# A change to a kernel

A Trainium2 kernel in Tile for eight cores. Each change is traced through the code before it is run; then its result is given, and at the end why.

## The inputs

From the reference program:

~~~python
kernel_name = 'mk_adaln_d1_jaxref_r8_1b26e7'
~~~

The reference program's inputs, by name, type and shape, before any split over the cores:

~~~text
L0_attn_x: bfloat16 [8, 1024, 128]
L0_attn_ln1_w: bfloat16 [6, 128]
L0_attn_ln1_b: bfloat16 [6, 128]
L0_attn_wq: bfloat16 [6, 128, 128]
L0_attn_wk: bfloat16 [6, 128, 128]
L0_attn_wv: bfloat16 [6, 128, 128]
L0_attn_wo: bfloat16 [6, 128, 128]
L0_attn_bo: bfloat16 [6, 128]
L0_attn_ln2_w: bfloat16 [6, 128]
L0_attn_ln2_b: bfloat16 [6, 128]
L0_attn_w1: bfloat16 [6, 128, 512]
L0_attn_w2: bfloat16 [6, 512, 128]
L0_ffn_w_gate: bfloat16 [352, 128]
L0_ffn_w_up: bfloat16 [352, 128]
L0_ffn_w_down: bfloat16 [128, 352]
L0_c: bfloat16 [8, 128]
L0_wmod: bfloat16 [128, 768]
~~~

## The kernel

This version passes the check below.

~~~python
from types import SimpleNamespace
import numpy as np
from concourse import mybir
F32 = mybir.dt.float32
F16 = mybir.dt.float16
BF16 = mybir.dt.bfloat16
I32 = mybir.dt.int32
F32R = mybir.dt.float32r
I16 = mybir.dt.int16
AF = mybir.ActivationFunctionType
OP = mybir.AluOpType
AX = mybir.AxisListType
ALL = ("core_a", "core_b", "hbm")
DEPTH = 6
LN_EPS = 1e-5
CHUNKS = ((0, 2), (2, 2), (4, 2), (6, 2))
STAGGER = 4000
X0_V = (0,)
NORM_V = (1, 4)
GLU_V = ()
WARM = 12
HX_G = (0, 1, 4)
GX_G = (1, 3, 4)
GM_G = (1, 4)
NB_G = (0, 1)
LIMIT = 66.0
def input_shard_spec():
    return {"L0_attn_x": (ALL, None, None), "L0_c": (ALL, None)}
def _consts():
    ident = np.eye(128, dtype=np.float32)
    mask = np.kron(np.eye(8, dtype=np.float32), np.ones((16, 16), np.float32))
    c32 = np.concatenate([ident, mask], axis=1)
    cen = ident - np.float32(1.0 / 128.0)
    c16 = np.concatenate([ident, cen], axis=1).astype(np.float16)
    return c32, c16
def kernel(tc, ins, outs):
    nc = tc.nc
    V, S, G, T = nc.vector, nc.scalar, nc.gpsimd, nc.tensor
    ET = mybir.EngineType
    out = outs[0]
    x_in, c_in = ins["L0_attn_x"], ins["L0_c"]
    c32_np, c16_np = _consts()
    c32_d = nc.inline_tensor(c32_np, name="c32")
    c16_d = nc.inline_tensor(c16_np, name="c16")
    with (
        tc.sbuf_pool(name="const", bufs=1) as cp,
        tc.sbuf_pool(name="work", bufs=2) as wp,
        tc.sbuf_pool(name="wq", bufs=1) as wp1,
        tc.sbuf_pool(name="small", bufs=4) as sp,
        tc.psum_pool(name="res", bufs=1) as rp,
        tc.psum_pool(name="tp", bufs=2) as tpp,
        tc.psum_pool(name="gp", bufs=1) as gpp,
        tc.psum_pool(name="mm", bufs=3) as mp,
    ):
        def mm(out_, lhsT, rhs, start=True, stop=True):
            T.matmul(out_, lhsT, rhs, start=start, stop=stop, skip_group_check=True)
        c32 = cp.tile([128, 256], F32, name="c32s")
        c16 = cp.tile([128, 256], F16, name="c16s")
        x0 = cp.tile([128, 8, 128], BF16, name="x0")
        rows = cp.tile([30, 128], BF16, name="rows")
        wqkv = cp.tile([128, DEPTH, 3, 128], BF16, name="wqkv")
        wo_b = cp.tile([128, DEPTH, 128], BF16, name="wo_b")
        w1 = cp.tile([128, DEPTH, 512], BF16, name="w1")
        w2 = cp.tile([128, DEPTH, 4, 128], BF16, name="w2")
        wmod = cp.tile([128, 768], BF16, name="wmod")
        wf_b = cp.tile([128, 1120], BF16, name="wf_b")
        xv = x_in[0].rearrange("(p j) d -> p j d", p=128)
        crow = cp.tile([1, 128], BF16, name="crow")
        def lw(n, l0, l1):
            return ins["L0_attn_" + n][l0:l1].rearrange("l p d -> p l d")
        S.dma_start(out=crow[:], in_=c_in[:, :])
        S.dma_start(out=wmod[:, 0:256], in_=ins["L0_wmod"][:, 0:256])
        S.preload_act_table_set("natural_log_exp_and_others")
        S.dma_start(out=c16[:], in_=c16_d[:, :])
        S.dma_start(out=wmod[:, 256:768], in_=ins["L0_wmod"][:, 256:768])
        for i, n in enumerate(("ln1_w", "ln1_b", "ln2_w", "ln2_b", "bo")):
            G.dma_start(out=rows[6 * i:6 * i + 6, :], in_=ins["L0_attn_" + n][:, :])
        nc.sync.dma_start(out=x0[:, 0:4], in_=xv[:, 0:4])
        nc.sync.dma_start(out=x0[:, 4:8], in_=xv[:, 4:8])
        nc.sync.dma_start(out=c32[:], in_=c32_d[:, :])
        for i, n in ((1, "wk"), (0, "wq"), (2, "wv")):
            nc.sync.dma_start(out=wqkv[:, :, i], in_=lw(n, 0, 6))
        for l0, l1 in ((0, 1), (1, 6)):
            nc.sync.dma_start(out=w1[:, l0:l1], in_=lw("w1", l0, l1))
            nc.sync.dma_start(out=w2[:, l0:l1], in_=ins["L0_attn_w2"][l0:l1].rearrange("l (c p) d -> p l c d", p=128))
            if l0 == 0:
                nc.sync.dma_start(out=wo_b[:], in_=lw("wo", 0, 6))
        for i, n in enumerate(("w_gate", "w_up")):
            w = ins["L0_ffn_" + n]
            G.memset(wf_b[96:128, 384 * i + 256:384 * i + 384], 0.0)
            nc.sync.dma_start(out=wf_b[:, 384 * i:384 * i + 256].rearrange("p (c d) -> p c d", c=2),
                              in_=w[0:256, :].rearrange("(c p) d -> p c d", p=128))
            nc.sync.dma_start(out=wf_b[0:96, 384 * i + 256:384 * i + 384], in_=w[256:352, :])
        nc.sync.dma_start(out=wf_b[:, 768:1120], in_=ins["L0_ffn_w_down"][:, :])
        id32, mask = c32[:, 0:128], c32[:, 128:256]
        id16, cen = c16[:, 0:128], c16[:, 128:256]
        eps = cp.tile([128, 1], F32, name="eps")
        V.memset(eps[:], LN_EPS)
        ones_r = cp.tile([128, 128], F32, name="ones_r")
        V.memset(ones_r[:], 1.0)
        ones_b = cp.tile([128, 1], BF16, name="ones_b")
        V.memset(ones_b[:], 1.0)
        onesb2 = cp.tile([128, 128], BF16, name="onesb2")
        V.memset(onesb2[:], 1.0)
        rows16 = cp.tile([30, 128], F32, name="rows16")
        vec = cp.tile([128, 31], F32, name="vec")
        vecb = cp.tile([128, 31], BF16, name="vecb")
        idb = cp.tile([128, 128], BF16, name="idb")
        mask_r = cp.tile([128, 128], F32R, name="mask_r")
        cen_r = cp.tile([128, 128], F32R, name="cen_r")
        wo = cp.tile([128, DEPTH, 128], F32R, name="wo")
        w99 = cp.tile([128, DEPTH], F32, name="w99")
        bias = cp.tile([128, DEPTH, 6], F32, name="bias")
        wqk = cp.tile([128, DEPTH, 2, 128], F16, name="wqk")
        wv = cp.tile([128, DEPTH, 128], F32R, name="wv")
        w1f = cp.tile([128, DEPTH, 512], F16, name="w1f")
        w12 = cp.tile([128, DEPTH, 128], F16, name="w12")
        cc = cp.tile([128, DEPTH, 128], F32, name="cc")
        fb = cp.tile([128, DEPTH, 128], BF16, name="fb")
        def prep(l):
            t = {}
            def pool_a():
                t["sa"] = wp.tile([128, 384], F32R, name="sa")
                G.tensor_scalar(t["sa"][:], wqkv[:, l].rearrange("p a b -> p (a b)"), vec[:, 1 + l:2 + l], 1.0, OP.mult, OP.mult)
                t["bob"] = wp.tile([128, 128], BF16, name="bob")
                G.tensor_copy(t["bob"][:], vecb[:, 25 + l:26 + l].to_broadcast([128, 128]))
            def pool_b():
                t["s1"] = wp.tile([128, 512], F16, name="s1")
                G.tensor_scalar(t["s1"][:], w1[:, l], w99[:, l:l + 1], 1.0, OP.mult, OP.mult)
            def qkv_mm():
                t["pa"] = ps = mp.tile([128, 512], F32, tag="mm", name="pa")
                mm(ps[:, 0:384], cen_r[:], t["sa"][:])
                mm(ps[:, 384:385], wqkv[:, l, 0], vecb[:, 7 + l:8 + l])
                mm(ps[:, 385:386], wqkv[:, l, 2], vecb[:, 7 + l:8 + l])
                for c in range(4):
                    mm(ps[:, 386 + c:387 + c], w1[:, l, 128 * c:128 * c + 128], vecb[:, 19 + l:20 + l])
            def qk_ev():
                S.copy(wqk[:, l].rearrange("p a b -> p (a b)"), t["pa"][:, 0:256])
            def v_ev():
                ps = t["pa"]
                S.copy(bias[:, l], ps[:, 384:390])
                S.copy(wv[:, l], ps[:, 256:384])
                G.tensor_scalar(bias[:, l, 2:6], bias[:, l, 2:6], 0.99, 1.0, OP.mult, OP.mult)
                t["bv"] = wp.tile([128, 128], F32R, name="bv")
                G.tensor_copy(t["bv"][:], bias[:, l, 1:2].to_broadcast([128, 128]))
                t["cb"] = wp.tile([128, 4, 128], F16, name="cb")
                G.tensor_copy(t["cb"][:], bias[:, l, 2:6].unsqueeze(2).to_broadcast([128, 4, 128]))
            def w1_mm():
                t["pb"] = mp.tile([128, 512], F32, tag="mm", name="pb")
                mm(t["pb"][:], cen, t["s1"][:])
            def w1_ev():
                S.copy(w1f[:, l], t["pb"][:])
            def w1t_mm():
                t["pc"] = mp.tile([128, 1024], F16, tag="mm", name="pc")
                for c in range(4):
                    T.transpose(t["pc"][:, 128 * c:128 * c + 128], w1f[:, l, 128 * c:128 * c + 128], id16)
            def w1t_ev():
                t["w1T"] = wp.tile([128, 512], F16, name="w1T")
                S.copy(t["w1T"][:], t["pc"][:, 0:512])
            def w2_mm():
                t["pd"] = ps = gpp.tile([128, 512], F32, tag="g", name="pd")
                for c in range(4):
                    mm(ps[:, 0:128], t["w1T"][:, 128 * c:128 * c + 128], w2[:, l, c], c == 0, c == 3)
                for c in range(4):
                    mm(ps[:, 128:256], t["cb"][:, c], w2[:, l, c], c == 0, c == 3)
                mm(ps[:, 256:384], t["bv"][:], wo[:, l], True, False)
                mm(ps[:, 256:384], t["bob"][:], idb[:], False, True)
            def cc_ev():
                V.tensor_scalar(cc[:, l], t["pd"][:, 256:384], 0.125, None, OP.mult)
            def w12_ev():
                V.tensor_scalar(w12[:, l], t["pd"][:, 0:128], 0.01 / 0.99, None, OP.mult)
            def fb_ev():
                V.tensor_scalar(fb[:, l], t["pd"][:, 128:256], 0.01 / 0.99 / 128, None, OP.mult)
            def everything():
                for f in (pool_a, pool_b, qkv_mm, qk_ev, v_ev, w1_mm, w1_ev, w1t_mm, w1t_ev, w2_mm, cc_ev, w12_ev, fb_ev):
                    f()
            return SimpleNamespace(**{k: v for k, v in locals().items() if callable(v)})
        def moments(src, n):
            st = sp.tile([128, n, 6], F32, name="st")
            mv = sp.tile([128, n, 2], F32, name="mv")
            for j in range(n):
                V.bn_stats(st[:, j], src(j))
            for j in range(n):
                V.bn_aggr(mv[:, j], st[:, j])
            return mv
        def stats(src, n):
            mv = moments(src, n)
            return mv, rstd(mv, n)
        def rstd(mv, n):
            lnv = sp.tile([128, n], F32, name="lnv")
            S.activation(lnv[:], mv[:, :, 1], AF.Ln, bias=eps[:, 0:1])
            r = sp.tile([128, n], F32, name="r")
            S.activation(r[:], lnv[:], AF.Exp, scale=-0.5)
            return r
        def norm_act(dst, src, mv, r, n):
            nmr = sp.tile([128, n], F32, name="nmr")
            V.scalar_tensor_tensor(nmr[:], mv[:, :, 0], -1.0, r[:], OP.mult, OP.mult)
            for j in range(n):
                S.activation(dst(j), src(j), AF.Identity, bias=nmr[:, j:j + 1], scale=r[:, j:j + 1])
        res = [rp.tile([128, 4, 128], F32, name=f"res{h}") for h in range(2)]
        mod = cp.tile([128, 6, 128], F32, name="mod")
        sgb = cp.tile([128, 128], F16, name="sgb")
        hx = cp.tile([128, 8, 128], F32, name="hx")
        mv0, r0 = {}, {}
        def x0_stats(h):
            mv0[h] = moments(lambda j: x0[:, 4 * h + j], 4)
        def modulation():
            cps = mp.tile([128, 512], F32, tag="mm", name="cps")
            mm(cps[:, 0:1], crow[:], ones_b[0:1, :])
            V.tensor_copy(vec[:, 0:1], cps[:, 0:1])
            sg = cp.tile([128, 3], F32, name="sg")
            S.activation(sg[:, 0:1], vec[:, 0:1], AF.Exp, scale=-1.0)
            S.activation(sg[:, 1:2], sg[:, 0:1], AF.Ln, bias=1.0)
            S.activation(sg[:, 2:3], sg[:, 1:2], AF.Exp, scale=-1.0)
            return sg
        def modulation2(sg):
            V.tensor_scalar(sgb[:], ones_r[:], sg[:, 2:3], vec[:, 0:1], OP.mult, OP.mult)
            mps = mp.tile([128, 512], F32, tag="mm", name="mps")
            mm(mps[:, 0:128], sgb[:], wmod[:, 128:256])
            V.tensor_scalar(mod[:, 1], mps[:, 0:128], 1.0, None, OP.add)
            seed_sa()
        def seed_sa():
            for h in range(2):
                mm(res[h][:], sgb[:], wmod[:, 0:128].unsqueeze(1).to_broadcast([128, 4, 128]), True, True)
        def h_a(h):
            norm_act(lambda j: hx[:, 4 * h + j], lambda j: x0[:, 4 * h + j], mv0[h], r0[h], 4)
        def h_b(h):
            hb = hx[:, 4 * h:4 * h + 4]
            V.tensor_tensor(hb, hb, mod[:, 1].unsqueeze(1).to_broadcast([128, 4, 128]), OP.mult)
            V.tensor_tensor(res[h][:], res[h][:], hb, OP.add)
        def vectors():
            V.tensor_copy(rows16[:], rows[:])
            vps = gpp.tile([128, 512], F32, tag="g", name="vps")
            T.transpose(vps[:, 0:30], rows16[:], id32[0:30, 0:30])
            V.tensor_copy(vec[:, 1:31], vps[:, 0:30])
            V.tensor_copy(vecb[:, 1:31], vec[:, 1:31])
        def pool_consts():
            G.tensor_copy(cen_r[:], cen)
            G.tensor_copy(mask_r[:], mask)
            G.tensor_copy(idb[:], id16)
            G.tensor_scalar(w99[:], vec[:, 13:19], 0.99, 1.0, OP.mult, OP.mult)
        preps = [prep(l) for l in range(DEPTH)]
        class LN:
            def __init__(self, nm):
                self.nm = nm
                self.y = [wp.tile([128, 4, 128], F16, name=f"y{nm}{h}") for h in range(2)]
                self.yT = [wp.tile([128, 4, 128], F16, name=f"yT{nm}{h}") for h in range(2)]
                self.r, self.tp, self.mv = {}, {}, {}
            def src(self, p):
                return res[p // 2][:, 2 * (p % 2):2 * (p % 2) + 2]
            def st(self, p, rs=True):
                self.mv[p] = moments(lambda j: self.src(p)[:, j], 2)
                if rs:
                    self.rs(p)
            def rs(self, p):
                self.r[p] = rstd(self.mv[p], 2)
            def tt(self, p):
                y = self.y[p // 2][:, 2 * (p % 2):2 * (p % 2) + 2]
                V.tensor_tensor(y, self.src(p), self.r[p][:].unsqueeze(2).to_broadcast([128, 2, 128]), OP.mult)
                tp = tpp.tile([128, 2, 128], F16, tag="tp", name="tp" + self.nm)
                for j in range(2):
                    T.transpose(tp[:, j], y[:, j], id16)
                self.tp[p] = tp
            def ev(self, p, act):
                (S.copy if act else V.tensor_copy)(self.yT[p // 2][:, 2 * (p % 2):2 * (p % 2) + 2], self.tp[p][:])
        def warm(n):
            t = mp.tile([128, 512], F32, tag="mm", name="warm")
            for _ in range(n):
                mm(t[:], id16, w1f[:, 0])
        def attn(l, N, fill):
            ek = [wp.tile([128, 4, 128], BF16, name=f"ek{h}") for h in range(2)]
            qp, eq, sps, lns, lne, qs = {}, {}, {}, {}, {}, {}
            def k_mm(h):
                kp = mp.tile([128, 4, 128], F32, tag="mm", name="kp")
                for j in range(4):
                    mm(kp[:, j], N.yT[h][:, j], wqk[:, l, 1])
                S.activation(ek[h][:], kp[:], AF.Exp)
            def q_mm(h):
                qp[h] = mp.tile([128, 4, 128], F32, tag="mm", name="qps")
                mm(qp[h][:], wqk[:, l, 0], N.yT[h][:])
            def q_exp(h):
                eq[h] = wp.tile([128, 4, 128], F32R, name="eq")
                S.activation(eq[h][:], qp[h][:], AF.Exp, bias=bias[:, l, 0:1])
            def q_sum(h):
                sps[h] = tpp.tile([128, 512], F32, tag="tp", name="sps")
                mm(sps[h][:], mask_r[:], eq[h][:])
            def q_inv(h):
                lns[h] = wp.tile([128, 512], F32, name="lns")
                S.activation(lns[h][:], sps[h][:], AF.Ln)
                lne[h] = wp.tile([128, 4, 128], F32, name="lne")
                S.activation(lne[h][:].rearrange("p a b -> p (a b)"), lns[h][:], AF.Exp, scale=-1.0)
            def q_fin(h):
                qs[h] = wp.tile([128, 4, 128], F16, name="qs")
                V.tensor_tensor(qs[h][:], eq[h][:], lne[h][:], OP.mult)
            gt = None
            def alloc_g():
                nonlocal gt
                gt = gpp.tile([128, 512], F32, tag="g", name="gt")
            def g_mm(h):
                for j in range(4):
                    mm(gt[:, 0:128], N.y[h][:, j], ek[h][:, j], h + j == 0, h + j == 4)
                for j in range(4):
                    mm(gt[:, 128:129], ek[h][:, j], ones_b[:], False, h + j == 4)
            k_mm(0)
            q_mm(0)
            q_exp(0)
            fill("e0")
            N.ev(2, False)
            fill("e1")
            N.ev(3, False)
            fill("e2")
            k_mm(1)
            fill("k")
            q_mm(1)
            q_exp(1)
            q_sum(0)
            q_inv(0)
            alloc_g()
            g_mm(0)
            g_mm(1)
            warm(1)
            gts = wp.tile([128, 128], F32R, name="gts")
            V.tensor_copy(gts[:], gt[:, 0:128])
            rs = sp.tile([128, 1], F32, name="rsk")
            V.reciprocal(rs[:], gt[:, 128:129])
            q_sum(1)
            q_inv(1)
            mm(gt[:, 256:384], wv[:, l], gts[:])
            warm(1)
            cxs = wp.tile([128, 128], F32R, name="cxs")
            V.tensor_tensor(cxs[:], gt[:, 256:384], mask, OP.mult)
            mm(gt[:, 384:512], cxs[:], wo[:, l])
            fill("g0")
            q_fin(0)
            M = wp.tile([128, 128], F16, name="M")
            V.scalar_tensor_tensor(M[:], gt[:, 384:512], rs[:, 0:1], cc[:, l], OP.mult, OP.add)
            fill("g1")
            q_fin(1)
            for h in range(2):
                for j in range(4):
                    mm(res[h][:, j], qs[h][:, j], M[:], False, True)
            fill("g")
        def ffn(l, fill, last):
            L = LN("f")
            hp, hd = {}, {}
            def h_mm(h, c):
                hp[h, c] = gpp.tile([128, 512], F32, tag="g", name="hpg") if c == 3 else mp.tile([128, 512], F32, tag="mm", name="hp")
                mm(hp[h, c][:], w1f[:, l, 128 * c:128 * c + 128], L.yT[h][:])
            def relu(h, c, act):
                hd[h, c] = wp.tile([128, 512], F16, name="hd", bufs=4)
                b = bias[:, l, 2 + c:3 + c]
                if act:
                    S.activation(hd[h, c][:], hp[h, c][:], AF.Relu, bias=b)
                else:
                    V.tensor_scalar(hd[h, c][:], hp[h, c][:], b, 0.0, OP.add, OP.max)
            def o_mm(h, c):
                for j in range(4):
                    mm(res[h][:, j], hd[h, c][:, 128 * j:128 * j + 128], w2[:, l, c], False, True)
            def const_mm(h):
                mm(res[h][:], onesb2[:], fb[:, l].unsqueeze(1).to_broadcast([128, 4, 128]), False, True)
            def lin_mm(h):
                for j in range(4):
                    mm(res[h][:, j], L.yT[h][:, j], w12[:, l], False, True)
            L.st(0)
            L.st(1)
            L.st(2)
            warm(6)
            L.tt(0)
            L.tt(1)
            const_mm(0)
            L.ev(0, True)
            L.ev(1, True)
            L.tt(2)
            L.st(3)
            h_mm(0, 0)
            relu(0, 0, True)
            fill("p0")
            h_mm(0, 1)
            L.ev(2, False)
            L.tt(3)
            h_mm(0, 2)
            relu(0, 1, False)
            relu(0, 2, True)
            L.ev(3, False)
            lin_mm(0)
            h_mm(0, 3)
            o_mm(0, 0)
            relu(0, 3, False)
            fill("mid")
            o_mm(0, 1)
            const_mm(1)
            h_mm(1, 0)
            relu(1, 0, True)
            o_mm(0, 2)
            h_mm(1, 1)
            relu(1, 1, False)
            h_mm(1, 2)
            relu(1, 2, True)
            o_mm(0, 3)
            lin_mm(1)
            N = None if last else LN("a")
            h_mm(1, 3)
            relu(1, 3, True)
            if not last:
                N.st(0)
            o_mm(1, 0)
            if not last:
                N.st(1)
            o_mm(1, 1)
            o_mm(1, 2)
            o_mm(1, 3)
            if not last:
                fill("w")
                N.st(2)
                N.st(3)
                fill("w2")
                warm(3)
                N.tt(0)
                N.tt(1)
                N.ev(0, True)
                N.ev(1, True)
                N.tt(2)
                N.tt(3)
            return N
        sq = wp1.tile([128, DEPTH, 2, 128], BF16, name="sq")
        bound = cp.tile([128, 3 * DEPTH + 1], F32, name="bound")
        flag = cp.tile([1, 1], I32, name="flag")
        def bound_sq():
            G.tensor_tensor(sq[:], wqk[:], wqk[:], OP.mult)
        def bound_mm():
            bp = mp.tile([128, 512], F32, tag="mm", name="bp")
            for l in range(DEPTH):
                for i in range(2):
                    mm(bp[:, 2 * l + i:2 * l + i + 1], sq[:, l, i], ones_b[:])
            S.activation(bound[:, 0:12], bp[:, 0:12], AF.Ln, scale=128.0)
            S.activation(bound[:, 0:12], bound[:, 0:12], AF.Exp, scale=0.5)
            S.activation(bound[:, 12:18], bias[:, :, 0], AF.Abs)
            bq = bound[:, 0:12].rearrange("p (l i) -> p l i", i=2)[:, :, 0]
            G.tensor_tensor(bq, bq, bound[:, 12:18], OP.add)
        def bound_max():
            V.tensor_reduce(bound[:, 18:19], bound[:, 0:12], AX.X, OP.max)
            bt = mp.tile([128, 512], F32, tag="mm", name="bt")
            T.transpose(bt[0:1, 0:128], bound[:, 18:19], id32)
            V.tensor_reduce(bound[0:1, 12:13], bt[0:1, 0:128], AX.X, OP.max)
            V.tensor_scalar(flag[:], bound[0:1, 12:13], LIMIT, None, OP.is_lt)
        def true_max_layers():
            seed_sa()
            for h in range(2):
                V.tensor_tensor(res[h][:], res[h][:], hx[:, 4 * h:4 * h + 4], OP.add)
            for l in range(DEPTH):
                true_max_attn(l)
                ffn(l, lambda point: None, True)
        def true_max_attn(l):
            N = LN("a")
            for p in range(4):
                N.st(p)
                N.tt(p)
                N.ev(p, True)
            ek = [wp.tile([128, 4, 128], BF16, name=f"ek{h}") for h in range(2)]
            km = sp.tile([128, 4], F32, name="km")
            kT = []
            for h in range(2):
                kT.append(mp.tile([128, 512], F32, tag="mm", name="kT"))
                mm(kT[h][:], wqk[:, l, 1], N.yT[h][:])
                V.tensor_reduce(km[:, h:h + 1], kT[h][:], AX.X, OP.max)
            V.tensor_tensor(km[:, 2:3], km[:, 0:1], km[:, 1:2], OP.max)
            V.tensor_scalar(km[:, 3:4], km[:, 2:3], -1.0, None, OP.mult)
            for h in range(2):
                eT = wp.tile([128, 4, 128], BF16, tag="yTf0", name="eT")
                S.activation(eT[:].rearrange("p a b -> p (a b)"), kT[h][:], AF.Exp, bias=km[:, 3:4])
                tp = tpp.tile([128, 4, 128], BF16, tag="tp", name="tpk")
                for j in range(4):
                    T.transpose(tp[:, j], eT[:, j], idb[:])
                V.tensor_copy(ek[h][:], tp[:])
            gt = gpp.tile([128, 512], F32, tag="g", name="gt")
            for h in range(2):
                for j in range(4):
                    mm(gt[:, 0:128], N.y[h][:, j], ek[h][:, j], h + j == 0, h + j == 4)
                for j in range(4):
                    mm(gt[:, 128:129], ek[h][:, j], ones_b[:], False, h + j == 4)
            gts = wp.tile([128, 128], F32R, name="gts")
            V.tensor_copy(gts[:], gt[:, 0:128])
            rs = sp.tile([128, 1], F32, name="rsk")
            V.reciprocal(rs[:], gt[:, 128:129])
            mm(gt[:, 256:384], wv[:, l], gts[:])
            cxs = wp.tile([128, 128], F32R, name="cxs")
            V.tensor_tensor(cxs[:], gt[:, 256:384], mask, OP.mult)
            mm(gt[:, 384:512], cxs[:], wo[:, l])
            M = wp.tile([128, 128], F16, name="M")
            V.scalar_tensor_tensor(M[:], gt[:, 384:512], rs[:, 0:1], cc[:, l], OP.mult, OP.add)
            bd = wp.tile([128, 128], F32, tag="bv", name="bd")
            V.tensor_scalar(bd[:], id32, bias[:, l, 0:1], None, OP.mult)
            for h in range(2):
                qt = mp.tile([128, 4, 128], F32, tag="mm", name="qt")
                for j in range(4):
                    mm(qt[:, j], N.yT[h][:, j], wqk[:, l, 0], True, False)
                    mm(qt[:, j], ones_r[:], bd[:], False, True)
                qm = wp.tile([128, 32], F32, name="qm")
                e = wp.tile([128, 32, 16], F32, tag="lns", name="qe")
                qv = qt[:].rearrange("p a (b k) -> p (a b) k", k=16)
                V.tensor_reduce(qm[:], qv, AX.X, OP.max)
                V.tensor_tensor(e[:], qv, qm[:].unsqueeze(2).to_broadcast([128, 32, 16]), OP.subtract)
                S.activation(e[:], e[:], AF.Exp)
                V.tensor_reduce(qm[:], e[:], AX.X, OP.add)
                V.reciprocal(qm[:], qm[:])
                qn = wp.tile([128, 4, 128], F16, tag="qs", name="qn")
                V.tensor_tensor(qn[:].rearrange("p a (b k) -> p (a b) k", k=16), e[:],
                                qm[:].unsqueeze(2).to_broadcast([128, 32, 16]), OP.mult)
                tp = tpp.tile([128, 4, 128], F16, tag="tp", name="tpq")
                for j in range(4):
                    T.transpose(tp[:, j], qn[:, j], id16)
                qs = wp.tile([128, 4, 128], F16, name="qs")
                V.tensor_copy(qs[:], tp[:])
                for j in range(4):
                    mm(res[h][:, j], qs[:, j], M[:], False, True)
        def quant(dst, src, nb, bview, am_view, pool, nm, xe, re, dts):
            dt, sdt = dts
            bufs = 1 if nm[-1].isdigit() else 2
            it, em, cm = (I32, 0x7F800000, 1.5 * 2 ** 22) if dt is F32 else (I16, 0x7C00, 768.0)
            am = wp.tile([128, nb], F32, name="am" + nm, bufs=bufs)
            V.tensor_reduce(am[:], am_view, AX.X, OP.max, apply_absolute_value=True)
            yield
            rs = wp.tile([128, nb], F32, name="rs" + nm, bufs=bufs)
            rn = wp.tile([128, nb], F32, name="rn" + nm, bufs=bufs)
            V.tensor_scalar(rs[:], am[:], (1.0 + 2.0 ** -21) / 6.0, 1e-12, OP.mult, OP.max)
            yield
            V.reciprocal(rn[:], rs[:])
            yield
            sc = wp.tile([128, nb], sdt, name="sc" + nm, bufs=bufs)
            V.tensor_scalar(sc[:], am[:], 1.0 / 6.0, 1e-12, OP.mult, OP.max)
            yield
            xn = pool.tile([128, nb * 16], dt, name="xn" + nm, bufs=1)
            ct = pool.tile([128, nb * 16], dt, name="ct" + nm, bufs=1)
            xe[0].tensor_tensor(bview(xn, False), src, bview(rn, True), OP.mult)
            yield
            V.tensor_scalar(ct[:].bitcast(it), xn[:].bitcast(it), em, None, OP.bitwise_and)
            yield
            V.tensor_scalar(ct[:], ct[:], 1.0, cm, OP.max, OP.mult)
            yield
            re.tensor_tensor(xn[:], xn[:], ct[:], OP.add)
            yield
            re.tensor_tensor(xn[:], xn[:], ct[:], OP.subtract)
            yield
            xe[1].tensor_tensor(dst, bview(xn, False), bview(sc, True), OP.mult)
            yield
        wguT = cp.tile([128, 2, 352], F16, name="wguT")
        wdT = cp.tile([128, 3, 128], F16, name="wdT")
        wq16 = cp.tile([128, 6, 128], F16, name="wq16")
        wd16 = cp.tile([128, 352], F16, name="wd16")
        def kb(a):
            return lambda t, b: (t[:].rearrange("p (a b) -> p a b", a=a).unsqueeze(2).to_broadcast([128, a, 16, t.shape[1] // a])
                                 if b else t[:].rearrange("p (a k b) -> p a k b", a=a, k=16))
        def quant_gu(i):
            src = wf_b[:, 384 * i:384 * i + 384]
            return quant(wq16[:, 3 * i:3 * i + 3].rearrange("p a (k b) -> p a k b", k=16),
                  src.rearrange("p (a b k) -> p a k b", a=3, k=16), 24, kb(3),
                  src.rearrange("p (b k) -> p b k", k=16), wp1, "w", (G, G), G, (F32, F32))
        def quant_d():
            src = wf_b[:, 768:1120]
            return quant(wd16[:].rearrange("p (a k b) -> p a k b", a=1, k=16), src.rearrange("p (a b k) -> p a k b", a=1, k=16),
                  22, kb(1), src.rearrange("p (b k) -> p b k", k=16), wp1, "d", (G, G), G, (F32, F32))
        def quant_T():
            for i in range(2):
                tp = mp.tile([128, 1024], F16, tag="mm", name="tpw")
                for c in range(3):
                    n = 128 if c < 2 else 96
                    T.transpose(tp[:, 128 * c:128 * c + n], wq16[0:n, 3 * i + c, :], id16[0:n, 0:n])
                V.tensor_copy(wguT[:, i].rearrange("p (k b) -> p b k", k=16), tp[:, 0:352].rearrange("p (b k) -> p b k", k=16))
            tp = mp.tile([128, 1024], F16, tag="mm", name="tpw")
            for c in range(3):
                n = 128 if c < 2 else 96
                T.transpose(tp[0:n, 128 * c:128 * c + 128], wd16[:, 128 * c:128 * c + n], id16)
            V.tensor_tensor(wdT[:, 0:2], tp[:, 0:256].rearrange("p (a b) -> p a b", a=2), bc2(gates[:, 1]), OP.mult)
            V.tensor_tensor(wdT[0:96, 2, :], tp[0:96, 256:384], gates[0:96, 1], OP.mult)
        def mod_row(i):
            mps_ = tpp.tile([128, 512], F32, tag="tp", name="mps2")
            mm(mps_[:, 0:128], sgb[:], wmod[:, 128 * i:128 * i + 128])
            V.tensor_scalar(mod[:, i], mps_[:, 0:128], 1.0 if i == 4 else 0.0, None, OP.add)
        def gate(k, i):
            sgn = wp.tile([128, 128], F32, name="sgn")
            mag = wp.tile([128, 128], F32, name="mag")
            V.tensor_scalar(sgn[:], mod[:, i], 0.0, 2.0, OP.is_ge, OP.mult)
            V.scalar_tensor_tensor(mag[:], mod[:, i], -1.0, mod[:, i], OP.mult, OP.max)
            V.tensor_scalar(mag[:], mag[:], 0.25, None, OP.max)
            V.scalar_tensor_tensor(gates[:, k], sgn[:], -1.0, mag[:], OP.add, OP.mult)
        gates = cp.tile([128, 2, 128], F32, name="gates")
        def take(g, n=None):
            def go():
                for _ in g if n is None else range(n):
                    if n is not None:
                        next(g)
            return go
        q0, q1, q2 = quant_gu(0), quant_gu(1), quant_d()
        def first_prep():
            preps[1].w1_mm()
            preps[1].w1_ev()
            preps[2].pool_b()
        extra = {(0, "mid"): [lambda: mod_row(2)], (1, "mid"): [lambda: mod_row(5)], (2, "mid"): [lambda: mod_row(3), lambda: gate(0, 2)],
                 (3, "mid"): [lambda: mod_row(4)], (4, "mid"): [lambda: gate(1, 5)], (0, "k"): [preps[0].w2_mm, preps[0].cc_ev, preps[0].w12_ev, preps[0].fb_ev, first_prep], (1, "k"): [take(q0, 5)], (2, "k"): [take(q0), take(q1, 5)],
                 (3, "k"): [take(q1), take(q2, 5)], (4, "k"): [take(q2)], (5, "k"): [quant_T], (5, "e0"): [bound_sq], (5, "mid"): [bound_mm]}
        def inter(*gens):
            gens = list(gens)
            while gens:
                for g in list(gens):
                    if next(g, g) is g:
                        gens.remove(g)
        chunks = CHUNKS
        nt = [n for _, n in chunks]
        outs_sb = [cp.tile([128, n, 128], BF16, name=f"outs_sb{q}") for q, n in enumerate(nt)]
        every = [cp.tile([128, 8, 256], BF16, name=f"every{i}") for i in range(4)]
        x1 = [cp.tile([128, n, 128], F32, name=f"x1_{q}") for q, n in enumerate(nt)]
        hh = [cp.tile([128, n, 128], F32, name=f"hh{q}") for q, n in enumerate(nt)]
        h2q = [cp.tile([128, n, 352], BF16, name=f"h2q{q}") for q, n in enumerate(nt)]
        def bc2(t, n=2):
            return t.unsqueeze(1).to_broadcast([128, n, 128])
        def tiles_view(n):
            return lambda t, b: (t[:].rearrange("p (a b) -> p a b", a=n).unsqueeze(2).to_broadcast([128, n, 16, t.shape[1] // n])
                                 if b else t[:].rearrange("p (a k b) -> p a k b", a=n, k=16))
        mvs, rds = {}, {}
        def x1_q(q):
            j, n = chunks[q]
            V.tensor_tensor(x1[q][:], res[j // 4][:, j % 4:j % 4 + n], bc2(gates[:, 0], n), OP.mult)
        def x0_q(q, eng):
            j, n = chunks[q]
            eng.tensor_tensor(x1[q][:], x1[q][:], x0[:, j:j + n], OP.add)
        def mom_q(q):
            mvs[q] = moments(lambda j: x1[q][:, j], nt[q])
        def final_steps(cx):
            steps = {}
            def v1(n):
                return 64 + 1.05 * n
            def v2(n):
                return 62 + 0.53 * n
            def v4(n):
                return 66 + 0.265 * n
            def act(n):
                return 51 + 0.833 * n
            def pool(n):
                return 40 + 2.4 * n
            def small(n):
                return [v2(n), 58 + 6.5 * n, v2(n)]
            def quarter(q):
                n = nt[q]
                tiles = range(n)
                w, wide = 128 * n, 352 * n
                def add(name, eng, ns, after, work, take=(), give=()):
                    steps[q, name] = (eng, ns, [n if isinstance(n, tuple) else (q, n) for n in after], work, take, give)
                def pick(on_pool):
                    return G if q in on_pool else V
                def chain(nm, el, nb, gen, after, x_pool, m_pool):
                    x, m = ("G", pool(el)) if x_pool else ("V", v1(el)), ("G", pool(el)) if m_pool else ("V", v2(el))
                    at = [("V", v1(el))] + [("V", t) for t in small(nb)] + [x, ("V", v4(el)), ("V", v4(el)), ("V", v2(el)), ("V", v2(el)), m]
                    for i, (eng, t) in enumerate(at):
                        add(f"{nm}{i}", eng, t, after, lambda: next(gen))
                        after = [f"{nm}{i}"]
                add("x1", "V", v1(w), [(-1, "late")] if chunks[q][0] > 3 else [], lambda: x1_q(q))
                if q in X0_V:
                    add("x0", "V", v1(w), ["x1"], lambda: x0_q(q, V))
                else:
                    add("x0", "G", pool(w), ["x1"], lambda: x0_q(q, G))
                add("mom", "V", 60 + 290 * n, ["x0"], lambda: mom_q(q))
                add("rstd", "A", 400, ["mom"], lambda: rstd_q(q))
                if q in NORM_V:
                    add("nv", "V", 60 + 560 * n, ["rstd"], lambda: norm_v(q))
                    hh_done = "nv"
                else:
                    add("nmr", "V", 71, ["rstd"], lambda: nmr_q(q))
                    add("na", "A", 390 * n, ["nmr", (len(nt) - 1, "rstd")], lambda: norm_a(q))
                    add("nb", *(("G", pool(w)) if q in NB_G else ("V", v1(w))), ["na"], lambda: pick(NB_G).tensor_tensor(hh[q][:], hh[q][:], bc2(mod[:, 4], n), OP.mult))
                    add("nc", "G", pool(w), ["nb"], lambda: G.tensor_tensor(hh[q][:], hh[q][:], bc2(mod[:, 3], n), OP.add))
                    hh_done = "nc"
                hq[q] = wp.tile([128, n, 128], F16, name=f"hq{q}", bufs=1)
                g = quant(hq[q][:].rearrange("p a (k b) -> p a k b", k=16), hh[q][:].rearrange("p a (b k) -> p a k b", k=16),
                          8 * n, tiles_view(n), hh[q][:].rearrange("p a (b k) -> p (a b) k", k=16), wp, f"h{q}", (pick(HX_G), V), V, (F16, F16))
                before = []
                chain("h", w, 8 * n, g, [hh_done], q in HX_G, False)
                add("hT", "P", 110 * n, ["h9"], lambda: h_T(q), ("tp",))
                add("hC", "A", act(w), ["hT"], lambda: h_C(q), (), ("tp",))
                for j in tiles:
                    before = []
                    add(f"ga{j}", "P", 300, ["hC"], lambda j=j: gate_mm(q, j), ("mm",))
                    add(f"si{j}", "A", 344, [f"ga{j}", (-1, "table")] + before, lambda j=j: silu(q, j), (), ("mm",))
                    add(f"up{j}", "P", 300, [f"ga{j}"], lambda j=j: up_mm(q, j), ("mm",))
                    if q in GLU_V:
                        add(f"mu{j}", "V", 435, [f"si{j}", f"up{j}"], lambda j=j: glu_v(q, j), (), ("mm",))
                        continue
                    add(f"us{j}", "A", 344, [f"up{j}"] + before, lambda j=j: up_copy(q, j), (), ("mm",))
                    add(f"mu{j}", "G", 883, [f"si{j}", f"us{j}"], lambda j=j: glu(q, j))
                before = []
                h2[q] = wp.tile([128, n, 352], F32, name=f"h2{q}", bufs=1)
                g = quant(h2q[q][:].rearrange("p a (k b) -> p a k b", k=16), h2[q][:].rearrange("p a (k b) -> p a k b", k=16),
                          22 * n, tiles_view(n), h2[q][:].rearrange("p a (k b) -> p a b k", k=16), wp, f"g{q}", (pick(GX_G), pick(GM_G)), V, (F16, BF16))
                chain("g", wide, 22 * n, g, [f"mu{j}" for j in tiles], q in GX_G, q in GM_G)
                for c in range(3):
                    tag = "mm" if c == 1 else "tp"
                    add(f"dT{c}", "P", 110 * n, ["g9"], lambda c=c: down_T(q, c), (tag,))
                    if c == 1 and q == len(nt) - 1:
                        add(f"dC{c}", "V", v1(w) - 60, [f"dT{c}"], lambda c=c: down_C(q, c, V.tensor_copy), (), (tag,))
                    else:
                        add(f"dC{c}", "A", act(w), [f"dT{c}"], lambda c=c: down_C(q, c, S.copy), (), (tag,))
                add("dn", "P", 330 * n, ["dC0", "dC1", "dC2"], lambda: down_mm(q), ("mm",))
                add("out", "V", v1(w), ["dn"], lambda: out_q(q), (), ("mm",))
                add("cast", "D", 728 * n, ["out"], lambda: cast(q, cx))
                if chunks[q][0] + n in (2, 4, 6, 8):
                    add("store", "D", 1600, ["cast"] + ([(q - 1, "cast")] if n == 1 else []), lambda: store(chunks[q][0] // 2, cx))
            for q in range(len(nt)):
                quarter(q)
            bank = gpp.tile([128, 512], F32, tag="g", name="bank")
            for i in range(WARM):
                steps[9, f"w{i}"] = ("P", 250, [(9, f"w{i - 1}") if i else (len(nt) - 2, "g0")], lambda: mm(bank[:], id16, w1f[:, 0]), (), ())
            steps[-1, "late"] = ("L", 1200, [], lambda: None, (), ())
            steps[-1, "table"] = ("A", 1283, [(q, "rstd") for q in range(len(nt))], lambda: S.preload_act_table_set("silu_and_others"), (), ())
            return steps
        def emit(steps, depth):
            def lag(a, k):
                if k[1] in ("cast", "store"):
                    return 540 if k[1] == "cast" else 1350
                return 127 if steps[a][0] == steps[k][0] else 200
            rank = {}
            def way(k):
                if k not in rank:
                    eng, ns = steps[k][:2]
                    rank[k] = ns + max([way(n) + lag(k, n) for n in steps if k in steps[n][2]], default=0)
                return rank[k]
            free, end, held, holds = {}, {}, {p: [] for p in depth}, {}
            left = {k: way(k) + STAGGER * (3 - (k[0] if k[1] not in ("x1", "x0", "mom", "rstd", "late", "table") else -1)) for k in steps}
            while left:
                ready = {}
                for k in left:
                    eng, ns, after, work, take, give = steps[k]
                    if any(a not in end for a in after):
                        continue
                    t = max([free.get(eng, 0)] + [end[a] + lag(a, k) for a in after])
                    for p in take:
                        if len(held[p]) >= depth[p]:
                            given = held[p][-depth[p]][0]
                            t = max(t, given + 200)
                    if t < 1e9:
                        ready[k] = t
                first = min(ready, key=lambda k: ready[k])
                near = [k for k in ready if steps[k][0] == steps[first][0] and ready[k] <= ready[first] + 100]
                k = max(near, key=lambda k: left[k])
                eng, ns, after, work, take, give = steps[k]
                work()
                del left[k]
                free[eng] = end[k] = ready[k] + ns
                for p in take:
                    holds[k] = [1e9]
                    held[p].append(holds[k])
                if give:
                    holds[next(a for a in reversed(after) if a in holds)][0] = end[k]
            return max(end.values())
        hq, h2 = {}, {}
        hqT, pst, sl, us, h2T = {}, {}, {}, {}, {}
        def rstd_q(q):
            rds[q] = rstd(mvs[q], nt[q])
        def norm_v(q):
            for j in range(nt[q]):
                V.scalar_tensor_tensor(hh[q][:, j], x1[q][:, j], mvs[q][:, j, 0:1], mod[:, 4], OP.subtract, OP.mult)
            for j in range(nt[q]):
                V.scalar_tensor_tensor(hh[q][:, j], hh[q][:, j], rds[q][:, j:j + 1], mod[:, 3], OP.mult, OP.add)
        nmr = {}
        def nmr_q(q):
            nmr[q] = sp.tile([128, nt[q]], F32, name="nmr")
            V.scalar_tensor_tensor(nmr[q][:], mvs[q][:, :, 0], -1.0, rds[q][:], OP.mult, OP.mult)
        def norm_a(q):
            for j in range(nt[q]):
                S.activation(hh[q][:, j], x1[q][:, j], AF.Identity, bias=nmr[q][:, j:j + 1], scale=rds[q][:, j:j + 1])
        def h_T(q):
            pst[q] = tpp.tile([128, 1024], F16, tag="tp", name="tph")
            for j in range(nt[q]):
                T.transpose(pst[q][:, 128 * j:128 * j + 128], hq[q][:, j], id16)
        def h_C(q):
            hqT[q] = wp.tile([128, 128 * nt[q]], F16, name="hqT")
            S.copy(hqT[q][:], pst[q][:, 0:128 * nt[q]])
        def gate_mm(q, j):
            pst[q, j] = mp.tile([128, 512], F32, tag="mm", name="gp")
            mm(pst[q, j][:, 0:352], hqT[q][:, 128 * j:128 * j + 128], wguT[:, 0])
        def silu(q, j):
            sl[j] = wp.tile([128, 352], F32, name="sl", bufs=4)
            S.activation(sl[j][:], pst[q, j][:, 0:352], AF.Silu)
            sl[q, j] = sl[j]
        def up_mm(q, j):
            pst[q, j, 1] = mp.tile([128, 512], F32, tag="mm", name="up")
            mm(pst[q, j, 1][:, 0:352], hqT[q][:, 128 * j:128 * j + 128], wguT[:, 1])
        def up_copy(q, j):
            us[q, j] = wp.tile([128, 352], F32, name="us", bufs=4)
            S.copy(us[q, j][:], pst[q, j, 1][:, 0:352])
        def glu_v(q, j):
            V.tensor_tensor(h2[q][:, j], sl[q, j][:], pst[q, j, 1][:, 0:352], OP.mult)
        def glu(q, j):
            G.tensor_tensor(h2[q][:, j], sl[q, j][:], us[q, j][:], OP.mult)
        def down_T(q, c):
            if q not in h2T:
                h2T[q] = wp.tile([128, 3, 128 * nt[q]], BF16, name="h2T")
            n = 128 if c < 2 else 96
            pool, tag = (mp, "mm") if c == 1 else (tpp, "tp")
            pst[q, c, 2] = tp = pool.tile([128, 1024], BF16, tag=tag, name="tpg")
            for j in range(nt[q]):
                T.transpose(tp[0:n, 128 * j:128 * j + 128], h2q[q][:, j, 128 * c:128 * c + n], idb[:])
        def down_C(q, c, copy):
            n = 128 if c < 2 else 96
            copy(h2T[q][0:n, c], pst[q, c, 2][0:n, 0:128 * nt[q]])
        def down_mm(q):
            ops[q] = op = mp.tile([128, nt[q], 128], F32, tag="mm", name="op")
            for j in range(nt[q]):
                for c in range(3):
                    n = 128 if c < 2 else 96
                    mm(op[:, j], h2T[q][0:n, c, 128 * j:128 * j + 128], wdT[0:n, c], c == 0, c == 2)
        ops = {}
        def out_q(q):
            V.tensor_tensor(outs_sb[q][:], ops[q][:], x1[q][:], OP.add)
        def cast(q, cc_):
            j, n = chunks[q]
            cc_.remote_dma_broadcast_einops(every[j // 2][:, :, 128 * (j % 2):128 * (j % 2 + n)], outs_sb[q][:].rearrange("p a b -> p (a b)"),
                                            remote_sem=cc_.sems[q], repeat="R p f -> S p R f")
        def store(i, cc_):
            for q, (j, n) in enumerate(chunks):
                if j // 2 == i:
                    cc_.wait_inc(cc_.sems[q], 16, acquire=[every[i][:, :, 128 * (j % 2):128 * (j % 2 + n)]])
            nc.sync.dma_start(out=out[:, :, :].rearrange("r (p j) d -> p r j d", p=128)[:, :, 2 * i:2 * i + 2],
                              in_=every[i][:].rearrange("p r (j d) -> p r j d", j=2))
        def final():
            h2T.clear()
            with tc.collective(replica_groups=[list(range(8))], shared_outs=[e[:] for e in every], sems=len(chunks)) as cx:
                emit(final_steps(cx), {"tp": 2, "mm": 3})
        with tc.manual_schedule(engines={ET.PE, ET.Activation, ET.DVE, ET.Pool}):
            x0_stats(0)
            sg_ = modulation()
            r0[0] = rstd(mv0[0], 4)
            x0_stats(1)
            r0[1] = rstd(mv0[1], 4)
            h_a(0)
            h_a(1)
            modulation2(sg_)
            vectors()
            pool_consts()
            preps[0].pool_a()
            preps[0].pool_b()
            G.tensor_copy(wo[:], wo_b[:])
            preps[1].pool_a()
            preps[1].pool_b()
            N = LN("a")
            h_b(0)
            N.st(0)
            N.st(1)
            h_b(1)
            preps[0].qkv_mm()
            preps[0].qk_ev()
            preps[0].v_ev()
            N.tt(0)
            N.tt(1)
            N.st(2)
            N.st(3)
            N.ev(0, True)
            N.ev(1, True)
            preps[0].w1_mm()
            preps[0].w1_ev()
            N.tt(2)
            N.tt(3)
            preps[0].w1t_mm()
            preps[0].w1t_ev()
            for l in range(DEPTH):
                ready = preps[l]
                cur = preps[l + 1] if l + 1 < DEPTH else None
                far = preps[l + 2] if l + 2 < DEPTH else None
                def fill(point):
                    if cur:
                        if point == "g0":
                            cur.qkv_mm()
                        elif point == "g1":
                            cur.v_ev()
                            cur.qk_ev()
                        elif point == "g":
                            cur.w1t_mm()
                        elif point == "p0":
                            cur.w1t_ev()
                            if far:
                                far.pool_a()
                            if l + 3 < DEPTH:
                                preps[l + 3].pool_b()
                        elif point == "w2":
                            cur.w2_mm()
                    if far and point == "w":
                        far.w1_mm()
                        far.w1_ev()
                    if l:
                        if point == "e0":
                            ready.cc_ev()
                        elif point == "e1":
                            ready.w12_ev()
                        elif point == "e2":
                            ready.fb_ev()
                    for f in extra.get((l, point), ()):
                        f()
                attn(l, N, fill)
                N = ffn(l, fill, l + 1 == DEPTH)
            final()
            bound_max()
            es = [ET.PE, ET.Activation, ET.DVE, ET.Pool, ET.SP]
            safe = nc.values_load(flag[:], engines=es, min_val=0, max_val=1)
            with tc.If(safe == 0, preferred_fallthrough_block=False):
                S.preload_act_table_set("natural_log_exp_and_others")
                true_max_layers()
                final()
~~~

## The check

Each version is built for the chip and then run in the instruction-level simulator with its race detector on. The run must end, and the outputs must be finite and agree with the reference within bounds. A version can fail by a data race, a semaphore race, a deadlock, NaN or inf, wrong values, a read of memory that it has not written, or a refusal by the build. The simulator fills memory that was never written with NaN and refuses most reads of bytes that still belong to an earlier tile. Tile gives a tile its slot at its first write; tiles of one tag take their slots in the order in which the code first writes them, while other ready work may be reordered; a deadlock over slots is found when the kernel is built.

## Change 1, to the kernel above

~~~diff
--- before.py
+++ after.py
@@ -163,6 +163,11 @@
                     mm(ps[:, 0:128], t["w1T"][:, 128 * c:128 * c + 128], w2[:, l, c], c == 0, c == 3)
                 for c in range(4):
                     mm(ps[:, 128:256], t["cb"][:, c], w2[:, l, c], c == 0, c == 3)
+                if l:
+                    c_mm(ps)
+            def c_mm(ps=None):
+                if ps is None:
+                    t["pd"] = ps = gpp.tile([128, 512], F32, tag="g", name="pd")
                 mm(ps[:, 256:384], t["bv"][:], wo[:, l], True, False)
                 mm(ps[:, 256:384], t["bob"][:], idb[:], False, True)
             def cc_ev():
@@ -304,15 +309,25 @@
             k_mm(0)
             q_mm(0)
             q_exp(0)
-            fill("e0")
-            N.ev(2, False)
-            fill("e1")
-            N.ev(3, False)
-            fill("e2")
-            k_mm(1)
-            fill("k")
-            q_mm(1)
-            q_exp(1)
+            if l == 0:
+                N.tt(2)
+                N.tt(3)
+                N.ev(2, False)
+                N.ev(3, False)
+                k_mm(1)
+                q_mm(1)
+                q_exp(1)
+                fill("k")
+            else:
+                fill("e0")
+                N.ev(2, False)
+                fill("e1")
+                N.ev(3, False)
+                fill("e2")
+                k_mm(1)
+                fill("k")
+                q_mm(1)
+                q_exp(1)
             q_sum(0)
             q_inv(0)
             alloc_g()
@@ -591,12 +606,15 @@
                         next(g)
             return go
         q0, q1, q2 = quant_gu(0), quant_gu(1), quant_d()
+        def late_prep():
+            for f in ("w1_mm", "w1_ev", "w1t_mm", "w1t_ev", "w2_mm", "w12_ev", "fb_ev"):
+                getattr(preps[0], f)()
         def first_prep():
-            preps[1].w1_mm()
-            preps[1].w1_ev()
+            for f in ("w1_mm", "w1_ev", "w1t_mm", "w1t_ev"):
+                getattr(preps[1], f)()
             preps[2].pool_b()
-        extra = {(0, "mid"): [lambda: mod_row(2)], (1, "mid"): [lambda: mod_row(5)], (2, "mid"): [lambda: mod_row(3), lambda: gate(0, 2)],
-                 (3, "mid"): [lambda: mod_row(4)], (4, "mid"): [lambda: gate(1, 5)], (0, "k"): [preps[0].w2_mm, preps[0].cc_ev, preps[0].w12_ev, preps[0].fb_ev, first_prep], (1, "k"): [take(q0, 5)], (2, "k"): [take(q0), take(q1, 5)],
+        extra = {(0, "mid"): [first_prep, lambda: mod_row(2)], (1, "mid"): [lambda: mod_row(5)], (2, "mid"): [lambda: mod_row(3), lambda: gate(0, 2)],
+                 (3, "mid"): [lambda: mod_row(4)], (4, "mid"): [lambda: gate(1, 5)], (0, "k"): [preps[0].c_mm, preps[0].cc_ev], (0, "g"): [late_prep], (1, "k"): [take(q0, 5)], (2, "k"): [take(q0), take(q1, 5)],
                  (3, "k"): [take(q1), take(q2, 5)], (4, "k"): [take(q2)], (5, "k"): [quant_T], (5, "e0"): [bound_sq], (5, "mid"): [bound_mm]}
         def inter(*gens):
             gens = list(gens)
@@ -854,12 +872,6 @@
             N.st(3)
             N.ev(0, True)
             N.ev(1, True)
-            preps[0].w1_mm()
-            preps[0].w1_ev()
-            N.tt(2)
-            N.tt(3)
-            preps[0].w1t_mm()
-            preps[0].w1t_ev()
             for l in range(DEPTH):
                 ready = preps[l]
                 cur = preps[l + 1] if l + 1 < DEPTH else None
@@ -871,10 +883,11 @@
                         elif point == "g1":
                             cur.v_ev()
                             cur.qk_ev()
-                        elif point == "g":
+                        elif point == "g" and l:
                             cur.w1t_mm()
                         elif point == "p0":
-                            cur.w1t_ev()
+                            if l:
+                                cur.w1t_ev()
                             if far:
                                 far.pool_a()
                             if l + 3 < DEPTH:
~~~

### Trace

1. Hunks, in order.
 - `w2_mm`: the `bv`/`bob` products into `ps[:, 256:384]` move to a new `c_mm`. `w2_mm` still calls it when `l` is non-zero; for layer 0, `c_mm()` takes its own `gpp` tile (tag "g", one slot).
 - `attn`: for l == 0, `N.tt(2)`, `N.tt(3)`, both `ev`, `k_mm(1)`, `q_mm(1)` and `q_exp(1)` run before `fill("k")`. This touches tags "tp" (2) and "mm" (3).
 - `late_prep` is new: layer 0's `w1_mm` to `fb_ev`, run at (0, "g"). `first_prep` grows by `w1t_mm`, `w1t_ev`.
 - `extra`: `first_prep` moves from (0, "k") to (0, "mid"); (0, "k") becomes `c_mm`, `cc_ev`.
 - Prologue: `preps[0].w1_mm`, `w1_ev`, `N.tt(2)`, `N.tt(3)`, `w1t_mm`, `w1t_ev` are removed.
 - `fill`: `cur.w1t_mm` at "g" and `cur.w1t_ev` at "p0" are skipped for l == 0.

2. Is `c_mm` bound and does it read written data? It is a local of `prep`, so `locals()` exports it. At (0, "k") it reads `t["bv"]` (from `v_ev` in the prologue), `wo[:, 0]` (from `G.tensor_copy(wo[:], wo_b[:])`), `t["bob"]` (from `pool_a`) and `idb` (from `pool_consts`). All four are issued earlier. The output is 128 columns of one 2 KiB bank, started with `True, False` and continued with `False, True`. `cc_ev` reads `t["pd"][:, 256:384]`, exactly those columns.

3. Does the single "g" slot cycle at layer 0? First writes run in this order: `vps`, `pd` from `c_mm`, `gt` from `alloc_g`, `pd` from `late_prep`'s `w2_mm`, `hpg`. The first `pd` is last read by `cc_ev` at "k", before `g_mm(0)`. `gt` is last read by `M`'s `scalar_tensor_tensor`, before `fill("g")`. The second `pd` is read by `w12_ev` and `fb_ev` inside `late_prep`, before `h_mm(0, 3)`. Each release precedes the next take in the code.
 Overwriting `t["pd"]` is harmless because `cc_ev` has already taken the old tile. For l = 0 the second `w2_mm` skips columns 256:384, and nobody reads them there.

4. "tp" at layer 0: `tt(0)` and `tt(1)` are released by `ev(0)` and `ev(1)` in the prologue. Then `tt(2)`, `tt(3)` take the two slots, `ev(2, False)` and `ev(3, False)` free them, and `sps` follows. The statistics `N.r[2]` and `N.r[3]` come from `N.st(2)`, `N.st(3)`, which the prologue keeps. `k_mm(1)` reads `yT[1]` after both `ev`. This is in order.

5. "s1" has two slots. First writes now go 0, 1, then 3 (`preps[3].pool_b` at (0, "p0")), then 2 (`first_prep` at (0, "mid")), then 4.
 - s1 of 0 is read by `late_prep`'s `w1_mm` at "g", before "p0". s1 of 1 is read by `first_prep`'s `w1_mm`, before `preps[2].pool_b`. s1 of 2 is read at (0, "w").
 - For s1 of 4 at (1, "p0"), the slot of 2 is free. Were the slot of 3 taken instead, Pool would stall until (1, "w"), where `preps[3].w1_mm` needs only s1 of 3, already written.
 No cycle appears in either case.

6. Which reads lose their writer when the prologue's `preps[0].w1_mm()` and `w1_ev()` go? `w1_ev` is `S.copy(w1f[:, l], t["pb"][:])`, the only statement that writes `w1f`. The readers of `w1f[:, 0]` are:
 - `w1t_mm` of layer 0, now in `late_prep` after `w1_ev`;
 - `h_mm` in `ffn(0)`, after (0, "g");
 - `warm`, whose body is `mm(t[:], id16, w1f[:, 0])`;
 - the `bank` matmuls of `final_steps`, far later.
 The third needs its own trace, since `warm` is also called inside `attn`.

7. Trip l = 0 of `attn`, by hand: `k_mm(0)`, `q_mm(0)`, `q_exp(0)`, `tt(2)`, `tt(3)`, `ev(2)`, `ev(3)`, `k_mm(1)`, `q_mm(1)`, `q_exp(1)`, `fill("k")` (= `c_mm`, `cc_ev`), `q_sum(0)`, `q_inv(0)`, `alloc_g`, `g_mm(0)`, `g_mm(1)`, then `warm(1)`. A second `warm(1)` follows `mm(gt[:, 256:384], wv[:, l], gts[:])`. Only after the `res` matmuls comes `fill("g")`, which runs `late_prep` and the first `w1_ev`.
 Does any other layer write `w1f` earlier? `preps[1].w1_ev` formerly ran at (0, "k") and now runs at (0, "mid"), in `ffn(0)`. `preps[2].w1_ev` is at (0, "w"). So when the first `warm(1)` is issued, no byte of the `w1f` tile has been written, in layer 0 or any other. In the version before, the prologue's `w1_ev` wrote `w1f[:, 0]` ahead of both calls.

8. Can reordering rescue it? The block is under `tc.manual_schedule` for PE, Activation, DVE and Pool, so the code order is kept on those engines. Dependency tracking also goes by program order: the later `w1_ev` becomes a write that must follow the warm reads, not a producer for them. Nothing between the tile call for `w1f` and `warm(1)` fills it: no memset, no DMA. The Trainium skill describes a matmul as streaming `rhs` from SBUF, so all 512 fp16 columns of the 128 partitions really are read.

9. Does the unused result matter? The warm tile `t` is never read, so the wrong data does not reach `res` or the outputs; the mm slot is simply reused with `start=True`. The read itself is nonetheless of memory that holds the fill value, or of a tile that has no slot yet because its first write lies ahead. The check lists such a read as a failure on its own. A NaN in the scratch bank would be its consequence, not an earlier event.

10. Remaining places. `first_prep` at "mid" uses `preps[1].s1` (prologue `pool_b`) and writes `w1T`, later read by `cur.w2_mm` at (0, "w2"). The skipped `w1t_mm` and `w1t_ev` for l == 0 are replaced there. `cb` and `bv` of layer 1, written at (0, "g1"), take second slots while layer 0's `cb` waits for `late_prep`. `w12[:, 0]` and `fb[:, 0]` are written at "g", before `const_mm(0)` and `lin_mm(0)`. `bound_sq` reads `wqk`, which is untouched. No second fault is found.

11. Weighing: the rearranged slots, groups and layer-0 data all close. One access does not: the two `warm(1)` calls in `attn` at l = 0 read `w1f[:, 0]` before any write of that tile. It is met on every schedule, in the first layer. The forecast is a read of never-written memory; a refusal or cycle at build over the slotless tile, or a report as NaN, is the less likely form.

Verdict before the run: it reads memory that it has not written, or goes out of bounds (chance of passing: 3 in 100).

### Result

The version read memory that it had not written, or went out of bounds.

~~~text
concourse.bass_interp.WorkerFailure: Worker process crashed during simulation: 1 (exit code 1), 2 (exit code 1), 3 (exit code 1), 4 (exit code 1), 5 (exit code 1), 6 (exit code 1), 7 (exit code 1), 8 (exit code 1)
Worker 1 raised RuntimeError: Attempt to read data for sbuf tensor w1f_176 (id: 32) accessed memory that's uninitialized
(The other workers' errors are in this exception's `raised`, and on stderr.)
~~~

## Trying a fix

Steps 6 and 7 found this fault. The message's `w1f_176` is the tile `w1f`, which both `warm(1)` calls of `attn` at l = 0 read before `late_prep` runs `w1_ev`. All eight workers crashed; the cut text gives worker 1's error. `wmod`, loaded by DMA, supplies 512 written columns; the later `bank` matmuls are safe.

~~~diff
--- before.py
+++ after.py
@@ -272,5 +272,5 @@
             t = mp.tile([128, 512], F32, tag="mm", name="warm")
             for _ in range(n):
-                mm(t[:], id16, w1f[:, 0])
+                mm(t[:], id16, wmod[:, 0:512])
         def attn(l, N, fill):
             ek = [wp.tile([128, 4, 128], BF16, name=f"ek{h}") for h in range(2)]
~~~

Two DMAs fill all 768 columns of `wmod` ahead of every `warm`, and nothing rewrites them. An fp16 stationary operand with bf16 `wmod` already occurs in `modulation2`. The output stays 512 fp32 columns in one bank, and no tile is added. The moved layer-0 steps keep their writers and slot releases in order for tags g, mm, tp and s1. A second fault hidden behind the first remains the main risk, a small one. Chance of passing: 90 in 100.

The patched version passed the check.

The pass shows that the simulator refused no read and that the outputs agree with the reference; the patched version was not run on a chip. The patch cures the fault and keeps every warming matmul. It also alters the `warm` calls in `ffn`, which were safe, and makes the first `warm(1)` wait for the DMA of `wmod[:, 256:768]`. Guarding the two `warm(1)` lines for layer 0 is another place to mend, at the price of two matmuls.

## Why change 1 failed

The rule that decides is the stated check: a plain matmul's read of memory not written fails, even when its result is discarded. Before the change the prologue's `preps[0].w1_ev()` protected the two `warm(1)` lines.

On a chip only the checker objects: the `warm` tile is never read, and later users of tag "mm" open with a `start=True` matmul or a transpose. By the Trainium skill's PSUM page both overwrite rather than add, so stale bytes reach no output (not run).

The trace in hindsight. The forecast was right. Steps 6 and 7 decided it, and they hold: the writers of `w1f` were listed, then layer 0 was walked to the first `warm(1)`. Step 9's reuse with `start=True` leaves out tiles of tag "mm" such as `pc`, which open with a transpose. Step 8's first ground rests on an assumption, that `tc.manual_schedule` keeps the code order, since its implementation is not printed; its second ground, dependency tracking by program order, is enough without it. Step 5's alternative slot for layer 4's `s1` was left hypothetical. The result settles the form that steps 9 and 11 left open: the fault came in simulation as an uninitialized read, not at build or as NaN. The slot order of steps 3 to 5 is supported by the patched version, which keeps those lines and passes. The pass also agrees with step 10, which found no second fault.

To carry over. When a producer is moved later in a kernel, list every reader of its tile, including dummy warming matmuls whose results are discarded, and check that each still follows a write of the bytes that it reads.
